# A change to a kernel

A Trainium2 kernel in raw Bass. Each change is traced through the code before it is run; then its result is given, and at the end why.

## The inputs

From the reference program:

~~~python
kernel_name = 'mk_adaln_ffn_d1_seqx_r2_9873a9'
~~~

The reference program's inputs, by name, type and shape:

~~~text
x: float32 [8, 512, 2048]
itok_B_3_7: int32 [8]
L0_cond_A: float32 [8, 2048, 16]
L0_cond_B: float32 [8, 16, 2048]
L0_ffn_weight: float32 [2048, 2048]
L0_ffn_bias: float32 [2048]
L0_ffn_gate_w: float32 [8, 2048]
L0_ffn_in_channel_scale: float32 [8, 2048]
L0_ffn_out_channel_scale: float32 [8, 2048]
~~~

## The kernel

This version passes the check below.

~~~python
from contextlib import ExitStack
import concourse.bass as bass
from concourse import mybir
P = 128
F32 = mybir.dt.float32
F16 = mybir.dt.float16
BF16 = mybir.dt.bfloat16
I32 = mybir.dt.int32
ALU = mybir.AluOpType
ACT = mybir.ActivationFunctionType
AX = mybir.AxisListType
def adaln_ffn(nc, x, ids, lora_a, lora_b, weight, bias, gate_w, ics, ocs, out):
    NB, S, H = x.shape
    NA, O, R = lora_a.shape
    E = gate_w.shape[0]
    C = H // P
    T = S // P
    QW = 512
    Q = O // QW
    CQ = C // Q
    RE = R * E
    BW = R + E
    CT = 32
    PARTS = 3
    K2 = PARTS * PARTS * E
    UN = Q * T
    WT = O // P
    HALF = C // 2
    OSB = 2
    XTB = 4
    assert CQ * CT == P and BW <= CT and XTB == CQ
    assert RE == P and NB * R == P and H == O and Q * CQ == C and CQ == T == 4 and NB == 8
    x_v = x.rearrange("b (t p) h -> b p t h", p=P)
    out_v = out.rearrange("b (t p) h -> b p t h", p=P)
    a_v = lora_a.rearrange("a (p c) r -> a p (c r)", c=C)
    w_v = weight.rearrange("(w p) h -> w p h", p=P)
    gate_v = gate_w.rearrange("e (p c) -> p e c", c=C)
    ics_v = ics.rearrange("e (p c) -> p e c", c=C)
    with ExitStack() as ctx:
        def sb(name, shape, dt):
            return ctx.enter_context(nc.sbuf_tensor(name, shape, dt))
        def ps(name, shape, dt):
            return ctx.enter_context(nc.psum_tensor(name, shape, dt))
        def sem(name):
            return ctx.enter_context(nc.semaphore(name))
        wt = sb("sign_w_T", [P, C, O], F16)
        xb = sb("x_rows", [P, 2, T, H], F32)
        bc = sb("bx_logit_weights", [P, C, NB, BW], F32)
        bcur = sb("bx_logit_weights_now", [P, 2, C, CT], F32)
        asel = sb("a_selected", [P, NB, C, R], F32)
        icss = sb("in_scale_scaled", [P, E, C], F32)
        icsb = sb("in_scale_entry", [P, E * C], F32)
        gate = sb("gate_cols", [P, E, C], F32)
        g = sb("g_parts", [P, 2, 2, C, RE], F16)
        gtmp = sb("g_full", [P, 2, CQ, RE], F32)
        m = sb("m_rows", [P, O], F32)
        xT = sb("x_T", [P, XTB, T, P], F32)
        biasb = sb("bias_rows", [P, O], F32)
        oparts = sb("out_scale_stack", [K2, O], BF16)
        pT = sb("p_T", [P, 2, T, P], F32)
        rT = sb("r_T", [K2, 2, T, P], BF16)
        work = sb("work", [P, (OSB + 2) * QW], F32)
        oscale = work[:, 0:OSB * QW].rearrange("p (n q) -> p n q", n=OSB)
        scaled = work[:, OSB * QW:(OSB + 2) * QW].rearrange("p (n q) -> p n q", n=2)
        sgn = work[:, 0:H].bitcast(F16).rearrange("p (n h) -> p n h", n=2)
        bsel = m
        acols = bc[:].rearrange("p c b w -> p (c b w)")[:, 0:C * P].rearrange("p (c n) -> p c n", c=C)
        ident = sb("ident", [P, P], F32)
        ident16 = sb("ident16", [P, P], F16)
        identb = sb("identb", [P, P], BF16)
        rw = sb("b_to_logits", [P, NB, E], F32)
        ga = sb("gate_a", [P, E], F32)
        diag = sb("batch_diag", [P, NB], F32)
        absmax = sb("absmax", [P, NB + 1], F32)
        allmax = sb("allmax", [P, NB + 1], F32)
        pow2 = sb("pow2", [P, NB + 1], F32)
        upscale = sb("upscale", [P, NB + 1], F32)
        unscale = sb("unscale", [P, NB], F32)
        unow = sb("unscale_now", [P, 2], F32)
        idrow = sb("id_row", [1, NB], I32)
        bxl = sb("bx_logits", [P, T, BW], F32)
        mx = sb("logit_max", [P, T], F32)
        ex = sb("exps", [P, T, E], F32)
        sm = sb("exp_sum", [P, T], F32)
        rs = sb("exp_sum_inv", [P, T], F32)
        rt = sb("routing", [P, T, E], F32)
        rd = sb("routing_rest", [P, T, E], F32)
        rparts = sb("routing_parts", [P, T, PARTS, PARTS, E], BF16)
        pn = sb("p_rows", [P, T, R, E], F32)
        ofull = biasb[0:E, :]
        op16 = [g[0:E, 1, 0].rearrange("p c n -> p (c n)").bitcast(BF16),
                g[0:E, 1, 1].rearrange("p c n -> p (c n)").bitcast(BF16),
                pT[0:E].rearrange("p a t n -> p (a t n)").bitcast(BF16)]
        accs = pn[:].rearrange("p t r e -> p (t r e)")
        fold = sb("tile_fold", [P, BW], F32)
        psM = ps("ps_m", [P, 2, QW], F32)
        psT = ps("ps_x_T", [P, 2, QW], F32)
        psPre = ps("ps_pre", [P, QW], F32)
        psOs = ps("ps_oscale", [P, QW], F32)
        psP = ps("ps_p_T", [P, T, P], F32)
        psS = ps("ps_small", [P, QW], F32)
        psA = psP[:].rearrange("p t n -> p (t n)")
        psB = [psM[:, 0], psM[:, 1], psT[:, 0], psT[:, 1]]
        acc = psS[:, 0:T * BW].rearrange("p (t w) -> p t w", t=T)
        psR = psS[:, QW // 2:QW].bitcast(BF16).rearrange("p (t n) -> p t n", t=T)
        psW = [psPre[:].bitcast(F16).rearrange("p (c n) -> p c n", c=HALF),
               psOs[:].bitcast(F16).rearrange("p (c n) -> p c n", c=HALF)]
        ids_in = sem("ids_in")
        gate_in = sem("gate_in")
        ics_in = sem("ics_in")
        bias_in = sem("bias_in")
        ocs_in = sem("ocs_in")
        a_in = sem("a_in")
        b_in = sem("b_in")
        w_in = [sem(f"w_in{i}") for i in range(4)]
        x_in = [[sem(f"x_in{i}_{q}") for q in range(Q)] for i in range(2)]
        stored = [[sem(f"stored{i}_{q}") for q in range(Q)] for i in range(2)]
        osplit = sem("osplit")
        ostack_in = sem("ostack_in")
        ident_ok = sem("ident_ok")
        opart_ok = sem("opart_ok")
        max_ok = sem("max_ok")
        allmax_ok = sem("allmax_ok")
        acols_ok = sem("acols_ok")
        bcur_zero = sem("bcur_zero")
        fold_ok = sem("fold_ok")
        ga_done = sem("ga_done")
        prep = sem("prep")
        rw_ok = sem("rw_ok")
        scale_ok = sem("scale_ok")
        ics_scaled = sem("ics_scaled")
        icsb_ok = sem("icsb_ok")
        bcmm_done = sem("bcmm_done")
        btr_done = sem("btr_done")
        bt_ok = sem("bt_ok")
        bc_ok = sem("bc_ok")
        sign_ok = sem("sign_ok")
        wtr_done = sem("wtr_done")
        wt_ok = sem("wt_ok")
        bcur_ok = sem("bcur_ok")
        gfull_ok = sem("gfull_ok")
        ghigh_ok = sem("ghigh_ok")
        glow_ok = sem("glow_ok")
        xtr_done = sem("xtr_done")
        xT_ok = sem("xT_ok")
        bx_done = sem("bx_done")
        acc_ok = sem("acc_ok")
        fold_done = sem("fold_done")
        m_done = sem("m_done")
        m_ok = sem("m_ok")
        chain = sem("chain")
        exp_in = sem("exp_in")
        exp_ok = sem("exp_ok")
        rp_ok = sem("rp_ok")
        pr_done = sem("pr_done")
        pT_ok = sem("pT_ok")
        rT_ok = sem("rT_ok")
        pre_done = sem("pre_done")
        os_done = sem("os_done")
        oscale_ok = sem("oscale_ok")
        mul_done = sem("mul_done")
        xbias_ok = sem("xbias_ok")
        out_ok = sem("out_ok")
        block = ctx.enter_context(nc.Block())
        UNITS = [[2 * s, 2 * s + 1] if 2 * s < C else [] for s in range(UN)]
        FOLD = C // 2
        SOFT = FOLD + 1
        PTR = SOFT + 3
        class Step:
            def __init__(self, j, par):
                self.j, self.par = j, par
            def at(self, per, c):
                if isinstance(self.j, int):
                    return per * (2 * self.j + self.par) + c
                return self.j * (2 * per) + (per * self.par + c)
            def half(self, per, c):
                return self.j * per + c
        def steps(eng, body):
            with eng.Fori(0, NB // 2 - 1) as j:
                body(Step(j, 0), True, True)
                body(Step(j, 1), True, True)
            body(Step(NB // 2 - 1, 0), True, False)
            body(Step(NB // 2 - 1, 1), False, False)
        @block.sync
        def _(sp):
            def load_x(b, par, q, who):
                return sp.dma_start(xb[:, par, :, q * QW:(q + 1) * QW],
                                    who[:, :, q * QW:(q + 1) * QW]).then_inc(x_in[par][q], 16)
            sp.dma_start(idrow[:], ids.rearrange("(a b) -> a b", a=1)).then_inc(ids_in, 16)
            sp.dma_start(icss[:], ics_v).then_inc(ics_in, 16)
            for w in range(WT):
                if w == 1:
                    sp.wait_ge(ids_in, 16)
                    for b in range(NB):
                        a = sp.value_load(idrow[0:1, b:b + 1], min_val=0, max_val=NA - 1)
                        sp.dma_start(asel[:, b].rearrange("p c r -> p (c r)"),
                                     a_v[bass.ds(a, 1)].rearrange("a p n -> (a p) n")).then_inc(a_in, 16)
                        sp.dma_start(bsel[b * R:(b + 1) * R, :],
                                     lora_b[bass.ds(a, 1)].rearrange("a r i -> (a r) i")).then_inc(b_in, 16)
                    sp.dma_start(gate[:], gate_v).then_inc(gate_in, 16)
                if w >= 4:
                    sp.wait_ge(sign_ok, w - 3)
                sp.dma_start(xb[:, 1, w % 4, :], w_v[w]).then_inc(w_in[w % 4], 16)
                if w % 4 == 1:
                    load_x(0, 0, w // 4, x_v[0])
                if w == 6:
                    sp.dma_start(ofull, ocs).then_inc(ocs_in, 16)
                if w == 10:
                    sp.wait_ge(opart_ok, 3)
                    for i in range(PARTS):
                        for jj in range(PARTS):
                            row = (i * PARTS + jj) * E
                            sp.dma_start(oparts[row:row + E, :], op16[jj]).then_inc(ostack_in, 16)
                    sp.dma_start(biasb[:], bias.rearrange("(a o) -> a o", a=1).broadcast_to([P, O])).then_inc(bias_in, 16)
            sp.wait_ge(sign_ok, WT)
            for q in range(Q):
                load_x(1, 1, q, x_v[1])
            def body(k, ahead, ahead2):
                b = k.at(1, 0)
                src_out = out_v[b] if isinstance(b, int) else out_v[bass.ds(b, 1)].rearrange("b p t h -> (b p) t h")
                def reload(q):
                    b2 = k.at(1, 2)
                    src = x_v[b2] if isinstance(b2, int) else x_v[bass.ds(b2, 1)].rearrange("b p t h -> (b p) t h")
                    sp.wait_ge(stored[k.par][q], k.half(16, 16))
                    load_x(b2, k.par, q, src)
                for q in range(Q):
                    sp.wait_ge(out_ok, k.at(UN, T * (q + 1)))
                    sp.dma_start(src_out[:, :, q * QW:(q + 1) * QW],
                                 xb[:, k.par, :, q * QW:(q + 1) * QW]).then_inc(stored[k.par][q], 16)
                    if ahead2 and q >= 1:
                        reload(q - 1)
                if ahead2:
                    reload(Q - 1)
            steps(sp, body)
            for par in range(2):
                for q in range(Q):
                    sp.wait_ge(stored[par][q], 16 * (NB // 2))
        @block.gpsimd
        def _(pool):
            nc.gpsimd.memset(ident[:], 0.0).then_inc(ident_ok, 1)
            pool.wait_ge(ident_ok, 1)
            nc.gpsimd.affine_select(out=ident[:], in_=ident[:], compare_op=ALU.not_equal, fill=1.0, base=0,
                                    pattern=[[-1, P]], channel_multiplier=1).then_inc(ident_ok, 1)
            pool.wait_ge(ident_ok, 2)
            nc.gpsimd.tensor_copy(ident16[:], ident[:]).then_inc(ident_ok, 1)
            nc.gpsimd.tensor_copy(identb[:], ident[:]).then_inc(ident_ok, 1)
            nc.gpsimd.memset(bcur[:], 0.0).then_inc(bcur_zero, 1)
            for jj in range(CQ):
                sl = slice(jj * CT, jj * CT + BW)
                if jj == 0:
                    nc.gpsimd.tensor_copy(fold[:], ident[:, sl]).then_inc(fold_ok, 1)
                else:
                    pool.wait_ge(fold_ok, jj)
                    nc.gpsimd.tensor_tensor(fold[:], fold[:], ident[:, sl], ALU.add).then_inc(fold_ok, 1)
            pool.wait_ge(max_ok, 2)
            nc.gpsimd.partition_all_reduce(allmax[:], absmax[:], P, bass.bass_isa.ReduceOp.max).then_inc(allmax_ok, 1)
            pool.wait_ge(scale_ok, 1)
            nc.gpsimd.tensor_tensor(icss[:], icss[:], upscale[:, NB:NB + 1].unsqueeze(2).broadcast_to([P, E, C]),
                                    ALU.mult).then_inc(ics_scaled, 1)
            pool.wait_ge(ics_scaled, 1)
            def scale_for(b, count, before):
                if before is not None:
                    pool.wait_ge(gfull_ok, before)
                u = upscale[:, b:b + 1] if isinstance(b, int) else upscale[:, bass.ds(b, 1)]
                nc.gpsimd.tensor_tensor(icsb[:], icss[:].rearrange("p e c -> p (e c)"), u.broadcast_to([P, E * C]),
                                        ALU.mult).then_inc(icsb_ok, 1)
                pool.wait_ge(icsb_ok, count)
            def g_full(b, par, grp, gate_count):
                a = asel[:, b] if isinstance(b, int) else asel[:, bass.ds(b, 1)].rearrange("p b c r -> p (b c) r")
                a = a[:, grp * CQ:(grp + 1) * CQ, :].unsqueeze(3).broadcast_to([P, CQ, R, E])
                for c in range(CQ):
                    cc = grp * CQ + c
                    i = nc.gpsimd.tensor_tensor(gtmp[:, grp % 2, c].rearrange("p (r e) -> p r e", e=E), a[:, c],
                                                icsb[:, cc:E * C:C].unsqueeze(1).broadcast_to([P, R, E]), ALU.mult)
                i.then_inc(gfull_ok, 1)
            def take_weights(b, par):
                src = bc[:, :, b, :] if isinstance(b, int) else bc[:, :, bass.ds(b, 1), :].rearrange("p c b w -> p c (b w)")
                nc.gpsimd.tensor_copy(bcur[:, par, :, 0:BW], src).then_inc(bcur_ok, 1)
                u = unscale[:, b:b + 1] if isinstance(b, int) else unscale[:, bass.ds(b, 1)]
                nc.gpsimd.tensor_copy(unow[:, par:par + 1], u).then_inc(bcur_ok, 1)
            for b in range(2):
                for grp in range(Q):
                    if b == 1 and grp == 0:
                        pool.wait_ge(ostack_in, 16 * K2 // E)
                    if grp == 0:
                        scale_for(b, b + 1, Q * b if b else None)
                    if 4 * b + grp >= 2:
                        pool.wait_ge(glow_ok, 4 * b + grp - 1)
                    g_full(b, b % 2, grp, None)
                    if 4 * b + grp == 1:
                        pool.wait_ge(bc_ok, 2)
                        take_weights(0, 0)
                        take_weights(1, 1)
            pool.wait_ge(bias_in, 16)
            def body(k, ahead, ahead2):
                if ahead2:
                    pool.wait_ge(bx_done, k.at(Q, Q))
                    pool.wait_ge(m_ok, k.at(Q, Q))
                    take_weights(k.at(1, 2), k.par)
                for s in range(UN):
                    q, t = divmod(s, T)
                    if s == 0:
                        pool.wait_ge(xtr_done, k.at(UN, UN))
                    xs = xb[:, k.par, t, q * QW:(q + 1) * QW]
                    nc.gpsimd.tensor_tensor(xs, xs, biasb[:, q * QW:(q + 1) * QW], ALU.add).then_inc(xbias_ok, 1)
                    if ahead2 and t == 1:
                        pool.wait_ge(glow_ok, k.at(Q, 2 * Q + q - 1))
                        if q == 0:
                            scale_for(k.at(1, 2), k.at(1, 3), k.at(Q, 2 * Q))
                        g_full(k.at(1, 2), k.par, q, None)
            steps(pool, body)
        @block.scalar
        def _(act):
            def g_high(par, grp):
                nc.scalar.activation(g[:, par, 0, grp * CQ:(grp + 1) * CQ, :], gtmp[:, grp % 2], ACT.Copy).then_inc(ghigh_ok, 1)
            def evac_x(u, count, tr, free):
                act.wait_ge(xtr_done, tr)
                if free is not None:
                    act.wait_ge(bx_done, free)
                nc.scalar.activation(xT[:, u % XTB], psT[:, u % 2, :].rearrange("p (t n) -> p t n", t=T), ACT.Copy).then_inc(xT_ok, 1)
            def evac_m(par, q, count, used):
                act.wait_ge(m_done, count)
                if used is not None:
                    act.wait_ge(pre_done, used)
                nc.scalar.activation(m[:, q * QW:(q + 1) * QW], psM[:, q % 2, :], ACT.Copy, scale=unow[:, par:par + 1]).then_inc(m_ok, 1)
            def exps(count):
                act.wait_ge(exp_in, count)
                nc.scalar.activation(ex[:], ex[:], ACT.Exp).then_inc(exp_ok, 1)
            def evac_r(par, count, used):
                act.wait_ge(pr_done, count)
                if used is not None:
                    act.wait_ge(os_done, used)
                nc.scalar.activation(rT[:, par], psR[0:K2], ACT.Copy).then_inc(rT_ok, 1)
            for w in range(WT):
                act.wait_ge(w_in[w % 4], 16 * (w // 4 + 1))
                if w >= 2:
                    act.wait_ge(wtr_done, 2 * (w - 1))
                nc.scalar.activation(sgn[:, w % 2, :], xb[:, 1, w % 4, :], ACT.Sign).then_inc(sign_ok, 1)
                if 3 <= w < 7 or w >= 8 and w < 12:
                    n = w - 3 if w < 7 else w - 4
                    act.wait_ge(gfull_ok, n + 1)
                    g_high(n // 4, n % 4)
                if w >= 3:
                    for u in range(3) if w == 3 else [w - 1]:
                        evac_x(u, None, u + 1, u // CQ if u >= XTB else None)
                if w >= 8 and w % 4 == 0:
                    if w == 8:
                        act.wait_ge(btr_done, Q)
                        act.wait_ge(bcur_ok, 4)
                    q = w // 4 - 2
                    evac_m(0, q, q + 1, None)
            evac_x(C - 1, None, C, Q - 1)
            evac_m(0, Q - 2, Q - 1, None)
            exps(1)
            evac_r(0, 1, None)
            evac_m(0, Q - 1, Q, None)
            def body(k, ahead, ahead2):
                for s in range(UN):
                    q, t = divmod(s, T)
                    act.wait_ge(os_done, k.at(UN, s + 1))
                    act.wait_ge(mul_done, k.at(UN, s + 1))
                    nc.scalar.activation(oscale[:, s % OSB, :], psOs[:], ACT.Copy).then_inc(oscale_ok, 1)
                    if ahead:
                        for u in UNITS[s]:
                            evac_x(u, None, k.at(C, C + u + 1), k.at(Q, Q + u // CQ))
                    if ahead2 and t == 2:
                        act.wait_ge(gfull_ok, k.at(Q, 2 * Q + q + 1))
                        if q == 0:
                            act.wait_ge(m_done, k.at(Q, Q))
                        g_high(k.par, q)
                    if ahead:
                        if s == SOFT:
                            exps(k.at(1, 2))
                        if s == PTR:
                            evac_r(1 - k.par, k.at(1, 2), k.at(UN, 1))
                        if t == 3:
                            evac_m(1 - k.par, q, k.at(Q, Q + q + 1), k.at(UN, s + 1))
            steps(act, body)
        @block.vector
        def _(dve):
            V = nc.vector
            def split_oscale():
                dve.wait_ge(ocs_in, 16)
                V.tensor_copy(op16[0], ofull).then_inc(opart_ok, 1)
                dve.wait_ge(opart_ok, 1)
                V.tensor_tensor(ofull, ofull, op16[0], ALU.subtract).then_inc(osplit, 1)
                dve.wait_ge(osplit, 1)
                V.tensor_copy(op16[1], ofull).then_inc(opart_ok, 1)
                dve.wait_ge(opart_ok, 2)
                V.tensor_tensor(op16[2], ofull, op16[1], ALU.subtract).then_inc(opart_ok, 1)
            def evac_w(w):
                for half in range(2):
                    dve.wait_ge(wtr_done, 2 * w + half + 1)
                    V.tensor_copy(wt[:, half * HALF:(half + 1) * HALF, w * P:(w + 1) * P], psW[half]).then_inc(wt_ok, 1)
            dve.wait_ge(ics_in, 16)
            V.tensor_reduce(absmax[:, NB:NB + 1], icss[:].rearrange("p e c -> p (e c)"), AX.X, ALU.max,
                            apply_absolute_value=True).then_inc(max_ok, 1)
            dve.wait_ge(a_in, 16 * NB)
            V.tensor_copy(acols.rearrange("p c (b r) -> p b c r", b=NB), asel[:]).then_inc(acols_ok, 1)
            V.tensor_reduce(absmax[:, 0:NB], asel[:].rearrange("p b c r -> p b (c r)"), AX.X, ALU.max,
                            apply_absolute_value=True).then_inc(max_ok, 1)
            dve.wait_ge(ident_ok, 4)
            V.tensor_reduce(diag[:], ident[:].rearrange("p (b r) -> p b r", r=R), AX.X, ALU.add).then_inc(prep, 1)
            dve.wait_ge(allmax_ok, 1)
            V.tensor_scalar(allmax[:], allmax[:], 2.0 ** -100, None, ALU.max).then_inc(prep, 1)
            dve.wait_ge(prep, 2)
            V.tensor_scalar(pow2[:].bitcast(I32), allmax[:].bitcast(I32), 0x7F800000, None,
                            ALU.bitwise_and).then_inc(prep, 1)
            dve.wait_ge(prep, 3)
            V.reciprocal(upscale[:], pow2[:]).then_inc(prep, 1)
            V.tensor_scalar(unscale[:], pow2[:, 0:NB], pow2[:, NB:NB + 1], 2.0 ** -13, ALU.mult, ALU.mult).then_inc(prep, 1)
            dve.wait_ge(prep, 4)
            V.tensor_scalar(upscale[:, 0:NB], upscale[:, 0:NB], 2.0 ** 7, None, ALU.mult).then_inc(prep, 1)
            V.tensor_scalar(upscale[:, NB:NB + 1], upscale[:, NB:NB + 1], 2.0 ** 6, None, ALU.mult).then_inc(scale_ok, 1)
            evac_w(0)
            dve.wait_ge(ga_done, 1)
            for n in range(Q):
                dve.wait_ge(btr_done, n + 1)
                V.tensor_copy(bc[:, n * CQ:(n + 1) * CQ, :, 0:R],
                              psB[n].rearrange("p (c b r) -> p c b r", c=CQ, b=NB)).then_inc(bt_ok, 1)
            V.tensor_copy(ga[:], psP[:, 0, 0:E]).then_inc(prep, 1)
            dve.wait_ge(prep, 7)
            V.tensor_tensor(rw[:], ga[:].unsqueeze(1).broadcast_to([P, NB, E]),
                            diag[:].unsqueeze(2).broadcast_to([P, NB, E]), ALU.mult).then_inc(rw_ok, 1)
            evac_w(1)
            for n in range(2):
                dve.wait_ge(bcmm_done, n + 1)
                V.tensor_copy(bc[:, n * HALF:(n + 1) * HALF, :, R:BW],
                              psM[:, n, :].rearrange("p (c b e) -> p c b e", c=HALF, b=NB)).then_inc(bc_ok, 1)
            def g_low(par, grp, count):
                dve.wait_ge(ghigh_ok, count)
                sl = slice(grp * CQ, (grp + 1) * CQ)
                V.tensor_tensor(g[:, par, 1, sl, :], gtmp[:, grp % 2], g[:, par, 0, sl, :], ALU.subtract).then_inc(glow_ok, 1)
            CH = 9
            def evac_acc(b, first):
                dve.wait_ge(bx_done, b(Q, Q))
                if not first:
                    dve.wait_ge(pr_done, b(1, 0))
                V.tensor_copy(accs, psA).then_inc(acc_ok, 1)
            def softmax(b, part):
                def link(i, c):
                    i.then_inc(chain, 1)
                    dve.wait_ge(chain, b(CH, c))
                if part == 0:
                    dve.wait_ge(fold_done, b(1, 1))
                    link(V.tensor_copy(bxl[:], acc), 1)
                    link(V.tensor_reduce(mx[:], bxl[:, :, R:BW], AX.X, ALU.max), 2)
                    V.tensor_tensor(ex[:], bxl[:, :, R:BW], mx[:].unsqueeze(2).broadcast_to([P, T, E]),
                                    ALU.subtract).then_inc(exp_in, 1)
                if part == 1:
                    dve.wait_ge(exp_ok, b(1, 1))
                    link(V.tensor_reduce(sm[:], ex[:], AX.X, ALU.add), 3)
                    link(V.reciprocal(rs[:], sm[:]), 4)
                    link(V.tensor_tensor(rt[:], ex[:], rs[:].unsqueeze(2).broadcast_to([P, T, E]), ALU.mult), 5)
                    V.tensor_tensor(pn[:], bxl[:, :, 0:R].unsqueeze(3).broadcast_to([P, T, R, E]),
                                    rt[:].unsqueeze(2).broadcast_to([P, T, R, E]), ALU.mult).then_inc(rp_ok, 1)
                if part == 2:
                    for i in range(PARTS):
                        src = rt if i == 0 else rd
                        for jj in range(PARTS):
                            ins = V.tensor_copy(rparts[:, :, i, jj, :], src[:])
                            if i == PARTS - 1:
                                if jj == PARTS - 1:
                                    ins.then_inc(rp_ok, 1)
                            elif jj == 0:
                                ins.then_inc(chain, 1)
                        if i < PARTS - 1:
                            dve.wait_ge(chain, b(CH, 6 + 2 * i))
                            link(V.tensor_tensor(rd[:], src[:], rparts[:, :, i, 0, :], ALU.subtract), 7 + 2 * i)
            def evac_p(par, count, used):
                dve.wait_ge(pr_done, count)
                if used is not None:
                    dve.wait_ge(pre_done, used)
                V.tensor_copy(pT[:, par], psP[:]).then_inc(pT_ok, 1)
            for w in range(2, WT):
                evac_w(w)
                if w == 5:
                    split_oscale()
                if 3 <= w < 7 or w >= 8 and w < 12:
                    n = w - 3 if w < 7 else w - 4
                    g_low(n // 4, n % 4, n + 1)
            fixed = lambda per, c: c
            evac_acc(fixed, True)
            softmax(fixed, 0)
            softmax(fixed, 1)
            softmax(fixed, 2)
            evac_p(0, 1, None)
            def body(k, ahead, ahead2):
                for s in range(UN):
                    q, t = divmod(s, T)
                    n = s % 2
                    if ahead and s == FOLD:
                        evac_acc(lambda per, c: k.at(per, per + c), False)
                    dve.wait_ge(pre_done, k.at(UN, s + 1))
                    dve.wait_ge(oscale_ok, k.at(UN, s + 1))
                    V.tensor_tensor(scaled[:, n], psPre[:], oscale[:, s % OSB], ALU.mult).then_inc(mul_done, 1)
                    dve.wait_ge(mul_done, k.at(UN, s + 3))
                    dve.wait_ge(xbias_ok, k.at(UN, s + 1))
                    xs = xb[:, k.par, t, q * QW:(q + 1) * QW]
                    V.tensor_tensor(xs, xs, scaled[:, n], ALU.add).then_inc(out_ok, 1)
                    if ahead2 and t == 3:
                        g_low(k.par, q, k.at(Q, 2 * Q + q + 1))
                    if ahead:
                        nxt = lambda per, c: k.at(per, per + c)
                        if SOFT <= s < SOFT + 3:
                            softmax(nxt, s - SOFT)
                        if s == PTR:
                            evac_p(1 - k.par, k.at(1, 2), k.at(UN, 1))
            for i in range(OSB):
                V.memset(mx[:, i:i + 1], 0.0).then_inc(mul_done, 1)
            steps(dve, body)
        @block.tensor
        def _(pe):
            mm = nc.tensor.matmul
            def transpose_x(u, par, loaded, free):
                if loaded is not None:
                    pe.wait_ge(x_in[par][u // CQ], loaded)
                if free is not None:
                    pe.wait_ge(xT_ok, free)
                for t in range(T):
                    i = nc.tensor.transpose(psT[:, u % 2, t * P:(t + 1) * P], xb[:, par, t, u * P:(u + 1) * P],
                                            ident[:])
                i.then_inc(xtr_done, 1)
            def product_x(grp, par, ready):
                pe.wait_ge(xT_ok, ready)
                for jj in range(CQ):
                    i = mm(psA[jj * CT:(jj + 1) * CT, :], bcur[:, par, grp * CQ + jj, :],
                           xT[:, jj].rearrange("p t n -> p (t n)"), start=(grp == 0), stop=(grp == Q - 1))
                i.then_inc(bx_done, 1)
            def fold_tiles(ready, free):
                if free is not None:
                    pe.wait_ge(rT_ok, free)
                pe.wait_ge(acc_ok, ready)
                for t in range(T):
                    i = mm(acc[:, t, :], accs[:, t * P:(t + 1) * P], fold[:], start=True, stop=True)
                i.then_inc(fold_done, 1)
            def product_m(q, t, par, free):
                if t == 0 and free is not None:
                    pe.wait_ge(m_ok, free)
                for c in range(t * CQ, (t + 1) * CQ):
                    for part in range(2):
                        i = mm(psM[:, q % 2, :], g[:, par, part, c, :], wt[:, c, q * QW:(q + 1) * QW],
                               start=(c == 0 and part == 0), stop=(c == C - 1 and part == 1))
                if t == T - 1:
                    i.then_inc(m_done, 1)
            def transpose_pr(ready):
                pe.wait_ge(rp_ok, ready)
                for t in range(T):
                    nc.tensor.transpose(psP[:, t, :], pn[:, t].rearrange("p r e -> p (r e)"), ident[:])
                for t in range(T):
                    i = nc.tensor.transpose(psR[0:K2, t, :], rparts[:, t].rearrange("p i j e -> p (i j e)"), identb[:])
                i.then_inc(pr_done, 1)
            def transpose_w(w):
                pe.wait_ge(sign_ok, w + 1)
                for half in range(2):
                    if w >= 1:
                        pe.wait_ge(wt_ok, 2 * (w - 1) + half + 1)
                    for c in range(HALF):
                        i = nc.tensor.transpose(psW[half][:, c, :],
                                                sgn[:, w % 2, half * HALF + c:H:C], ident16[:])
                    i.then_inc(wtr_done, 1)
            pe.wait_ge(ident_ok, 4)
            transpose_w(0)
            pe.wait_ge(gate_in, 16)
            pe.wait_ge(acols_ok, 1)
            for c in range(C):
                i = mm(psP[:, 0, 0:E], acols[:, c, :], gate[:, :, c], start=(c == 0), stop=(c == C - 1))
            i.then_inc(ga_done, 1)
            pe.wait_ge(b_in, 16 * NB)
            for c in range(C):
                i = nc.tensor.transpose(psB[c // CQ][:, (c % CQ) * P:(c % CQ + 1) * P], bsel[:, c * P:(c + 1) * P],
                                        ident[:])
                if c % CQ == CQ - 1:
                    i.then_inc(btr_done, 1)
            transpose_w(1)
            pe.wait_ge(rw_ok, 1)
            pe.wait_ge(bt_ok, Q)
            for c in range(C):
                i = mm(psM[:, c // HALF, (c % HALF) * NB * E:(c % HALF + 1) * NB * E], bsel[:, c * P:(c + 1) * P],
                       rw[:].rearrange("p b e -> p (b e)"), start=True, stop=True)
                if c % HALF == HALF - 1:
                    i.then_inc(bcmm_done, 1)
            transpose_w(2)
            transpose_x(0, 0, 16, None)
            transpose_x(1, 0, None, None)
            for w in range(3, WT + 4):
                if w <= WT:
                    u = w - 1
                    transpose_x(u, 0, 16 if u % CQ == 0 else None, u - 1)
                if w < WT:
                    transpose_w(w)
                if w >= 4:
                    q, t = divmod(w - 4, T)
                    if t == 0:
                        pe.wait_ge(wt_ok, 2 * w)
                        if q == 0:
                            pe.wait_ge(bc_ok, 2)
                    if q == 0:
                        pe.wait_ge(glow_ok, t + 1)
                    if w == WT + 3:
                        transpose_pr(2)
                    product_m(q, t, 0, q - 1 if q >= 2 else None)
                if w <= WT and w % CQ == 0:
                    if w == CQ:
                        pe.wait_ge(bcur_ok, 2)
                        pe.wait_ge(fold_ok, CQ)
                    product_x(w // CQ - 1, 0, w)
                if w == WT + 1:
                    fold_tiles(1, None)
            def body(k, ahead, ahead2):
                for s in range(UN):
                    q, t = divmod(s, T)
                    sl = slice(q * QW, (q + 1) * QW)
                    if s == 0:
                        pe.wait_ge(pT_ok, k.at(1, 1))
                    if t == 0:
                        pe.wait_ge(m_ok, k.at(Q, q + 1))
                    pe.wait_ge(mul_done, k.at(UN, s + 2))
                    mm(psPre[:], pT[:, k.par, t, :], m[:, sl], start=True, stop=True).then_inc(pre_done, 1)
                    if s == 0:
                        pe.wait_ge(rT_ok, k.at(1, 1))
                    mm(psOs[:], rT[:, k.par, t, :], oparts[:, sl], start=True, stop=True).then_inc(os_done, 1)
                    if ahead:
                        for u in UNITS[s]:
                            transpose_x(u, 1 - k.par,
                                        k.half(16, 16 + 16 * k.par) if u % CQ == 0 else None,
                                        k.at(C, C + u - 1))
                        if s == 0:
                            pe.wait_ge(glow_ok, k.at(Q, 2 * Q))
                            pe.wait_ge(bcur_ok, k.at(2, 4))
                        if s == FOLD:
                            fold_tiles(k.at(1, 2), None)
                        product_m(q, t, 1 - k.par, k.at(Q, Q + q - 1))
                        for u in UNITS[s]:
                            if u % CQ == CQ - 1:
                                product_x(u // CQ, 1 - k.par, k.at(C, C + u + 1))
                        if s == PTR:
                            transpose_pr(k.at(2, 4))
            pe.wait_ge(ostack_in, 16 * K2 // E)
            steps(pe, body)
_INS = ['x', 'itok_B_3_7', 'L0_cond_A', 'L0_cond_B', 'L0_ffn_weight', 'L0_ffn_bias', 'L0_ffn_gate_w',
        'L0_ffn_in_channel_scale', 'L0_ffn_out_channel_scale']
def kernel(**inputs):
    import numpy as _np
    import concourse.bacc as _bacc
    from concourse import mybir as _mybir
    from concourse.bass_utils import run_bass_kernel_spmd as _run
    nc = _bacc.Bacc("TRN2", target_bir_lowering=False, num_devices=1, dynamic_dma_scratch_size=1024)
    arrays, args = {}, []
    for name in _INS:
        a = _np.ascontiguousarray(inputs[name])
        arrays[f"in_{name}_dram"] = a
        args.append(nc.dram_tensor(f"in_{name}_dram", a.shape, _mybir.dt.from_np(a.dtype), kind="ExternalInput").ap())
    shape = inputs['x'].shape
    args.append(nc.dram_tensor("out_0_dram", shape, _mybir.dt.float32, kind="ExternalOutput").ap())
    adaln_ffn(nc, *args)
    r = _run(nc, [arrays], core_ids=[0])
    return r.results[0]["out_0_dram"]
~~~

## The check

Each version is built for the chip and then run in the instruction-level simulator with its race detector on. The run must end, and the outputs must be finite and agree with the reference within bounds. A version can fail by a data race, a semaphore race, a deadlock, NaN or inf, wrong values, a read of memory that it has not written, or a refusal by the build. The simulator fills memory that was never written with NaN and refuses most reads of bytes that still belong to an earlier tile.

## Change 1, to the kernel above

~~~diff
--- before.py
+++ after.py
@@ -78,6 +78,16 @@
         unscale = sb("unscale", [P, NB], F32)
         unow = sb("unscale_now", [P, 2], F32)
         idrow = sb("id_row", [1, NB], I32)
+        number = sb("number", [1, NB], I32)
+        numberf = sb("number_f", [1, NB], F32)
+        idf = sb("id_f", [1, NB], F32)
+        key = sb("key", [1, NB], F32)
+        pairs = sb("pairs", [1, 3, NB, NB], F32)
+        rank = sb("rank", [1, NB], F32)
+        sortedf = sb("sorted_f", [1, 2, NB], F32)
+        order = sb("order", [1, NB], I32)
+        adapter = sb("adapter", [1, NB], I32)
+        isnew = sb("is_new", [1, NB], I32)
         bxl = sb("bx_logits", [P, T, BW], F32)
         mx = sb("logit_max", [P, T], F32)
         ex = sb("exps", [P, T, E], F32)
@@ -106,6 +116,9 @@
         psW = [psPre[:].bitcast(F16).rearrange("p (c n) -> p c n", c=HALF),
                psOs[:].bitcast(F16).rearrange("p (c n) -> p c n", c=HALF)]
         ids_in = sem("ids_in")
+        number_ok = sem("number_ok")
+        sort_step = sem("sort_step")
+        order_ok = sem("order_ok")
         gate_in = sem("gate_in")
         ics_in = sem("ics_in")
         bias_in = sem("bias_in")
@@ -183,16 +196,20 @@
             body(Step(NB // 2 - 1, 1), False, False)
         @block.sync
         def _(sp):
-            def load_x(b, par, q, who):
-                return sp.dma_start(xb[:, par, :, q * QW:(q + 1) * QW],
-                                    who[:, :, q * QW:(q + 1) * QW]).then_inc(x_in[par][q], 16)
+            def entry(dram, k):
+                at = order[0:1, k:k + 1] if isinstance(k, int) else order[0:1, bass.ds(k, 1)]
+                b = sp.value_load(at, min_val=0, max_val=NB - 1)
+                return dram[bass.ds(b, 1)].rearrange("b p t h -> (b p) t h")
+            def load_x(src, par, q):
+                sp.dma_start(xb[:, par, :, q * QW:(q + 1) * QW],
+                             src[:, :, q * QW:(q + 1) * QW]).then_inc(x_in[par][q], 16)
             sp.dma_start(idrow[:], ids.rearrange("(a b) -> a b", a=1)).then_inc(ids_in, 16)
             sp.dma_start(icss[:], ics_v).then_inc(ics_in, 16)
             for w in range(WT):
                 if w == 1:
-                    sp.wait_ge(ids_in, 16)
+                    sp.wait_ge(order_ok, 3)
                     for b in range(NB):
-                        a = sp.value_load(idrow[0:1, b:b + 1], min_val=0, max_val=NA - 1)
+                        a = sp.value_load(adapter[0:1, b:b + 1], min_val=0, max_val=NA - 1)
                         sp.dma_start(asel[:, b].rearrange("p c r -> p (c r)"),
                                      a_v[bass.ds(a, 1)].rearrange("a p n -> (a p) n")).then_inc(a_in, 16)
                         sp.dma_start(bsel[b * R:(b + 1) * R, :],
@@ -201,8 +218,10 @@
                 if w >= 4:
                     sp.wait_ge(sign_ok, w - 3)
                 sp.dma_start(xb[:, 1, w % 4, :], w_v[w]).then_inc(w_in[w % 4], 16)
+                if w == 1:
+                    first = entry(x_v, 0)
                 if w % 4 == 1:
-                    load_x(0, 0, w // 4, x_v[0])
+                    load_x(first, 0, w // 4)
                 if w == 6:
                     sp.dma_start(ofull, ocs).then_inc(ocs_in, 16)
                 if w == 10:
@@ -213,19 +232,18 @@
                             sp.dma_start(oparts[row:row + E, :], op16[jj]).then_inc(ostack_in, 16)
                     sp.dma_start(biasb[:], bias.rearrange("(a o) -> a o", a=1).broadcast_to([P, O])).then_inc(bias_in, 16)
             sp.wait_ge(sign_ok, WT)
+            second = entry(x_v, 1)
             for q in range(Q):
-                load_x(1, 1, q, x_v[1])
+                load_x(second, 1, q)
             def body(k, ahead, ahead2):
-                b = k.at(1, 0)
-                src_out = out_v[b] if isinstance(b, int) else out_v[bass.ds(b, 1)].rearrange("b p t h -> (b p) t h")
+                here = entry(out_v, k.at(1, 0))
+                after = entry(x_v, k.at(1, 2)) if ahead2 else None
                 def reload(q):
-                    b2 = k.at(1, 2)
-                    src = x_v[b2] if isinstance(b2, int) else x_v[bass.ds(b2, 1)].rearrange("b p t h -> (b p) t h")
                     sp.wait_ge(stored[k.par][q], k.half(16, 16))
-                    load_x(b2, k.par, q, src)
+                    load_x(after, k.par, q)
                 for q in range(Q):
                     sp.wait_ge(out_ok, k.at(UN, T * (q + 1)))
-                    sp.dma_start(src_out[:, :, q * QW:(q + 1) * QW],
+                    sp.dma_start(here[:, :, q * QW:(q + 1) * QW],
                                  xb[:, k.par, :, q * QW:(q + 1) * QW]).then_inc(stored[k.par][q], 16)
                     if ahead2 and q >= 1:
                         reload(q - 1)
@@ -244,6 +262,7 @@
             pool.wait_ge(ident_ok, 2)
             nc.gpsimd.tensor_copy(ident16[:], ident[:]).then_inc(ident_ok, 1)
             nc.gpsimd.tensor_copy(identb[:], ident[:]).then_inc(ident_ok, 1)
+            nc.gpsimd.iota(number[:], pattern=[[1, NB]], base=0, channel_multiplier=0).then_inc(number_ok, 1)
             nc.gpsimd.memset(bcur[:], 0.0).then_inc(bcur_zero, 1)
             for jj in range(CQ):
                 sl = slice(jj * CT, jj * CT + BW)
@@ -293,16 +312,15 @@
                         take_weights(1, 1)
             pool.wait_ge(bias_in, 16)
             def body(k, ahead, ahead2):
-                if ahead2:
-                    pool.wait_ge(bx_done, k.at(Q, Q))
-                    pool.wait_ge(m_ok, k.at(Q, Q))
-                    take_weights(k.at(1, 2), k.par)
                 for s in range(UN):
                     q, t = divmod(s, T)
                     if s == 0:
                         pool.wait_ge(xtr_done, k.at(UN, UN))
                     xs = xb[:, k.par, t, q * QW:(q + 1) * QW]
                     nc.gpsimd.tensor_tensor(xs, xs, biasb[:, q * QW:(q + 1) * QW], ALU.add).then_inc(xbias_ok, 1)
+                    if ahead2 and s == 2:
+                        pool.wait_ge(oscale_ok, k.at(UN, 1))
+                        take_weights(k.at(1, 2), k.par)
                     if ahead2 and t == 1:
                         pool.wait_ge(glow_ok, k.at(Q, 2 * Q + q - 1))
                         if q == 0:
@@ -318,11 +336,8 @@
                 if free is not None:
                     act.wait_ge(bx_done, free)
                 nc.scalar.activation(xT[:, u % XTB], psT[:, u % 2, :].rearrange("p (t n) -> p t n", t=T), ACT.Copy).then_inc(xT_ok, 1)
-            def evac_m(par, q, count, used):
-                act.wait_ge(m_done, count)
-                if used is not None:
-                    act.wait_ge(pre_done, used)
-                nc.scalar.activation(m[:, q * QW:(q + 1) * QW], psM[:, q % 2, :], ACT.Copy, scale=unow[:, par:par + 1]).then_inc(m_ok, 1)
+            def evac_m(par, q):
+                return nc.scalar.activation(m[:, q * QW:(q + 1) * QW], psM[:, q % 2, :], ACT.Copy, scale=unow[:, par:par + 1])
             def exps(count):
                 act.wait_ge(exp_in, count)
                 nc.scalar.activation(ex[:], ex[:], ACT.Exp).then_inc(exp_ok, 1)
@@ -348,25 +363,30 @@
                         act.wait_ge(btr_done, Q)
                         act.wait_ge(bcur_ok, 4)
                     q = w // 4 - 2
-                    evac_m(0, q, q + 1, None)
+                    act.wait_ge(m_done, q + 1)
+                    evac_m(0, q).then_inc(m_ok, 1)
             evac_x(C - 1, None, C, Q - 1)
-            evac_m(0, Q - 2, Q - 1, None)
+            act.wait_ge(m_done, Q - 1)
+            evac_m(0, Q - 2).then_inc(m_ok, 1)
             exps(1)
             evac_r(0, 1, None)
-            evac_m(0, Q - 1, Q, None)
+            act.wait_ge(m_done, Q)
+            evac_m(0, Q - 1).then_inc(m_ok, 1)
             def body(k, ahead, ahead2):
+                if ahead:
+                    k1 = k.at(1, 1)
+                    at = isnew[0:1, k1:k1 + 1] if isinstance(k1, int) else isnew[0:1, bass.ds(k1, 1)]
+                    new = act.value_load(at, min_val=0, max_val=1)
                 for s in range(UN):
                     q, t = divmod(s, T)
+                    if ahead:
+                        for u in UNITS[s]:
+                            evac_x(u, None, k.at(C, C + u + 1), k.at(Q, Q + u // CQ))
                     act.wait_ge(os_done, k.at(UN, s + 1))
                     act.wait_ge(mul_done, k.at(UN, s + 1))
                     nc.scalar.activation(oscale[:, s % OSB, :], psOs[:], ACT.Copy).then_inc(oscale_ok, 1)
-                    if ahead:
-                        for u in UNITS[s]:
-                            evac_x(u, None, k.at(C, C + u + 1), k.at(Q, Q + u // CQ))
                     if ahead2 and t == 2:
                         act.wait_ge(gfull_ok, k.at(Q, 2 * Q + q + 1))
-                        if q == 0:
-                            act.wait_ge(m_done, k.at(Q, Q))
                         g_high(k.par, q)
                     if ahead:
                         if s == SOFT:
@@ -374,11 +394,41 @@
                         if s == PTR:
                             evac_r(1 - k.par, k.at(1, 2), k.at(UN, 1))
                         if t == 3:
-                            evac_m(1 - k.par, q, k.at(Q, Q + q + 1), k.at(UN, s + 1))
+                            with act.If(new == 1):
+                                act.wait_ge(pre_done, k.at(UN, s + 1))
+                                evac_m(1 - k.par, q)
+            act.wait_ge(order_ok, 3)
             steps(act, body)
         @block.vector
         def _(dve):
             V = nc.vector
+            def sort_entries():
+                steps_done = [0]
+                def link(i):
+                    steps_done[0] += 1
+                    i.then_inc(sort_step, 1)
+                    dve.wait_ge(sort_step, steps_done[0])
+                def along(a):
+                    return a.unsqueeze(1).broadcast_to([1, NB, NB])
+                def across(a):
+                    return a.unsqueeze(2).broadcast_to([1, NB, NB])
+                dve.wait_ge(number_ok, 1)
+                dve.wait_ge(ids_in, 16)
+                V.tensor_copy(idf[:], idrow[:])
+                link(V.tensor_copy(numberf[:], number[:]))
+                link(V.scalar_tensor_tensor(out=key[:], in0=idf[:], scalar=float(NB), in1=numberf[:],
+                                            op0=ALU.mult, op1=ALU.add))
+                link(V.tensor_tensor(pairs[:, 0], along(key[:]), across(key[:]), ALU.is_lt))
+                link(V.tensor_reduce(rank[:], pairs[:, 0], AX.X, ALU.add))
+                link(V.tensor_tensor(pairs[:, 0], along(rank[:]), across(numberf[:]), ALU.is_equal))
+                V.tensor_tensor(pairs[:, 1], pairs[:, 0], along(numberf[:]), ALU.mult)
+                link(V.tensor_tensor(pairs[:, 2], pairs[:, 0], along(idf[:]), ALU.mult))
+                link(V.tensor_reduce(sortedf[:], pairs[:, 1:3], AX.X, ALU.add))
+                V.tensor_copy(order[:], sortedf[:, 0]).then_inc(order_ok, 1)
+                V.tensor_copy(adapter[:], sortedf[:, 1]).then_inc(order_ok, 1)
+                V.tensor_tensor(isnew[:, 1:NB], sortedf[:, 1, 1:NB], sortedf[:, 1, 0:NB - 1],
+                                ALU.not_equal).then_inc(order_ok, 1)
+            sort_entries()
             def split_oscale():
                 dve.wait_ge(ocs_in, 16)
                 V.tensor_copy(op16[0], ofull).then_inc(opart_ok, 1)
@@ -534,14 +584,14 @@
                 for t in range(T):
                     i = mm(acc[:, t, :], accs[:, t * P:(t + 1) * P], fold[:], start=True, stop=True)
                 i.then_inc(fold_done, 1)
-            def product_m(q, t, par, free):
+            def product_m(q, t, par, free, tell=True):
                 if t == 0 and free is not None:
                     pe.wait_ge(m_ok, free)
                 for c in range(t * CQ, (t + 1) * CQ):
                     for part in range(2):
                         i = mm(psM[:, q % 2, :], g[:, par, part, c, :], wt[:, c, q * QW:(q + 1) * QW],
                                start=(c == 0 and part == 0), stop=(c == C - 1 and part == 1))
-                if t == T - 1:
+                if t == T - 1 and tell:
                     i.then_inc(m_done, 1)
             def transpose_pr(ready):
                 pe.wait_ge(rp_ok, ready)
@@ -608,34 +658,47 @@
                 if w == WT + 1:
                     fold_tiles(1, None)
             def body(k, ahead, ahead2):
-                for s in range(UN):
-                    q, t = divmod(s, T)
-                    sl = slice(q * QW, (q + 1) * QW)
-                    if s == 0:
-                        pe.wait_ge(pT_ok, k.at(1, 1))
-                    if t == 0:
-                        pe.wait_ge(m_ok, k.at(Q, q + 1))
-                    pe.wait_ge(mul_done, k.at(UN, s + 2))
-                    mm(psPre[:], pT[:, k.par, t, :], m[:, sl], start=True, stop=True).then_inc(pre_done, 1)
-                    if s == 0:
-                        pe.wait_ge(rT_ok, k.at(1, 1))
-                    mm(psOs[:], rT[:, k.par, t, :], oparts[:, sl], start=True, stop=True).then_inc(os_done, 1)
-                    if ahead:
-                        for u in UNITS[s]:
-                            transpose_x(u, 1 - k.par,
-                                        k.half(16, 16 + 16 * k.par) if u % CQ == 0 else None,
-                                        k.at(C, C + u - 1))
+                def slots(make_m):
+                    for s in range(UN):
+                        q, t = divmod(s, T)
+                        sl = slice(q * QW, (q + 1) * QW)
+                        if ahead:
+                            for u in UNITS[s]:
+                                transpose_x(u, 1 - k.par,
+                                            k.half(16, 16 + 16 * k.par) if u % CQ == 0 else None,
+                                            k.at(C, C + u - 1))
+                            if s == FOLD:
+                                fold_tiles(k.at(1, 2), None)
+                            if make_m:
+                                if s == 0:
+                                    pe.wait_ge(glow_ok, k.at(Q, 2 * Q))
+                                product_m(q, t, 1 - k.par, None, False)
                         if s == 0:
-                            pe.wait_ge(glow_ok, k.at(Q, 2 * Q))
-                            pe.wait_ge(bcur_ok, k.at(2, 4))
-                        if s == FOLD:
-                            fold_tiles(k.at(1, 2), None)
-                        product_m(q, t, 1 - k.par, k.at(Q, Q + q - 1))
-                        for u in UNITS[s]:
-                            if u % CQ == CQ - 1:
-                                product_x(u // CQ, 1 - k.par, k.at(C, C + u + 1))
-                        if s == PTR:
+                            pe.wait_ge(pT_ok, k.at(1, 1))
+                            pe.wait_ge(rT_ok, k.at(1, 1))
+                        pe.wait_ge(mul_done, k.at(UN, s + 2))
+                        mm(psPre[:], pT[:, k.par, t, :], m[:, sl], start=True, stop=True).then_inc(pre_done, 1)
+                        mm(psOs[:], rT[:, k.par, t, :], oparts[:, sl], start=True, stop=True).then_inc(os_done, 1)
+                        if ahead:
+                            for u in UNITS[s]:
+                                if u == CQ - 1:
+                                    pe.wait_ge(bcur_ok, k.at(2, 4))
+                                if u % CQ == CQ - 1:
+                                    product_x(u // CQ, 1 - k.par, k.at(C, C + u + 1))
+                        if ahead and s == PTR:
                             transpose_pr(k.at(2, 4))
+                if ahead:
+                    k1 = k.at(1, 1)
+                    at = isnew[0:1, k1:k1 + 1] if isinstance(k1, int) else isnew[0:1, bass.ds(k1, 1)]
+                    new = pe.value_load(at, min_val=0, max_val=1)
+                    with pe.If(new == 1):
+                        slots(True)
+                    with pe.Else():
+                        slots(False)
+                else:
+                    slots(False)
+            pe.wait_ge(m_ok, Q)
+            pe.wait_ge(order_ok, 3)
             pe.wait_ge(ostack_in, 16 * K2 // E)
             steps(pe, body)
 _INS = ['x', 'itok_B_3_7', 'L0_cond_A', 'L0_cond_B', 'L0_ffn_weight', 'L0_ffn_bias', 'L0_ffn_gate_w',
~~~

### Trace

1. Hunks in order.
 - SBUF: ten one-partition tiles (`number` to `isnew`; `pairs` is [1,3,8,8]).
 - Semaphores: `number_ok`, `sort_step`, `order_ok`.
 - Sync: `entry()` picks the batch through `order`; adapters come from `adapter`; `load_x` takes a source.
 - Pool: an `iota` into `number`; `take_weights` moves to s == 2 behind `oscale_ok`; its `bx_done` and `m_ok` waits go.
 - Scalar: `evac_m` loses its waits and, in the loop, its `m_ok`; it sits in `act.If(new == 1)`; `evac_x` moves before the `os_done` wait; the `m_done` wait before `g_high` goes.
 - Vector: `sort_entries` at the head.
 - Tensor: `slots(True/False)` under If/Else; `m_ok`, `m_done` leave the loop; transposes and `product_m` precede the slot's `psPre` matmul.

2. Shapes and space. RE = 128 and NB*R = 128 give R = 16, E = 8. T = 4; C = 16, H = O = 2048, Q = 4, UN = 16. Bytes per partition: wt 65536, xb 65536, bc 12288, bcur 4096, asel 8192, icss+icsb+gate 1536, g 16384, gtmp 4096, m 8192, xT 8192, biasb 8192, oparts 4096, pT 4096, rT 2048, work 8192: 220672. Identities 1024; rw to idrow 536; softmax tiles with rparts 1392; pn 2048; fold 96: 225768. The new tiles take 8*32 + 768 + 64 = 1088, giving 226856. The limit is 229376, less the 1024 scratch that the builder call asks for, about 223 KiB. About 1,300 bytes remain, and rounding each small tile to 32 bytes costs under 200. It fits.

3. Is the sort right, and is every byte written first? `number` comes from Pool's iota, waited by `number_ok` 1; `idrow` by `ids_in` 16. `key = 8*id + number` is distinct. `pairs[i,j] = key[j] < key[i]`, and the sum over j is rank[i]. Next, `pairs[p,j] = rank[j] == p`, so the two products summed over j give batch number and id at position p. `sortedf` is [1,2,8], matching the reduce of [1,2,8,8]. Every dependent pair has a `link` between. Where only the second of two writers increments, the strict FIFO of VectorE covers the first. Overwriting `pairs[:,0]` follows the linked reduce. All values are exact small integers. `isnew[0]` is never written; readers use k1 = 1 to 7 only.

4. Readers of the sorted tiles: sync waits `order_ok` 3 before its first `value_load`; ACT and PE wait 3 before `steps`. One engine supplies the three increments, so 3 means all. Start-up cycle? DVE needs ids and iota, neither of which waits on DVE. Closed.

5. Data mapping. `asel[b]`, `bsel` rows, `bc`, `upscale` and `unscale` are all indexed by sorted position; x and out both go through `order`. Positions hold a permutation, so out rows are each stored once.

6. Is m complete without `m_done`? ACT at slot 4q+3 waits `pre_done` 16k+4q+4. PE issues `product_m(q,3)` ahead of that slot's `psPre` matmul. The Trainium skill's TensorE page states that matmuls start and complete in program order, so the whole group is in PSUM, and the old m columns have been read. RAW and WAR both close on `act.wait_ge(pre_done, k.at(UN, s + 1))`.

7. May PE overwrite psM before ACT reads it? Bank 0, q = 0 evacuated after slot 3; next start at slot 8, before slot 8's own wait. The last wait, slot 7, is `mul_done` 16k+9: two memsets plus muls of slots 0–6. Mul 6 waited `oscale_ok` 16k+7, issued by ACT after the slot 3 evacuation, and ACT is FIFO. Across entries: q = 2 evacuated at slot 11, bank 0 restarted at next slot 0; the last wait was slot 15, covering mul 14. q = 3 evacuated at slot 15, bank 1 restarted at next slot 4; slot 3's wait covers mul 2 of the new entry, whose oscale is later than that evacuation. First trip: `pe.wait_ge(m_ok, Q)`. Closed.

8. Does `psPre` read finished m? Next slot 0 waits mul 15, thus oscale 15, after q = 0..2 evacuations. q = 3 is read at slot 12, whose wait covers mul 11. Closed.

9. Pool's moved `take_weights` overwrites bcur[par k] and unow[par k]. `oscale_ok` 16k+1 means PE finished slot 0's psOs of entry k, after all `product_x` of entry k in body k-1; and ACT's last `evac_m` of entry k preceded that oscale. Both old waits are replaced. The fresh values: PE's `bcur_ok` 2k+4 at slot 1 needs entries through k+1, supplied in body k-1 or the prologue. ACT's unow read follows `pre_done` of slot 3, issued after that wait, in either branch.

10. The removed wait at `g_high`: entry k's `product_m` ran in body k-1, and ACT already waited `os_done` 16k+3 before g_high at slot 2. `g_low` follows `ghigh_ok`. For the new product, `glow_ok` 4k+8 covers entry k+1. If skipped, no g is read.

11. Deadlock from the reordering? Body k slot 0: PE transposes u = 0, 1 needing x of entry k+1, reloaded in sync's body k-1, which needs only stores of k-1. ACT evacuates u = 0, 1 with `bx_done` 4k+4, already reached; then os, oscale, mul. Slot 1: u = 2, 3, then product_x(0). Slot 2: evac u = 4 needs `bx_done` 4k+5, from PE slot 1, which needs mul 0. No cycle. Slot 8: fold_tiles now before psPre 8 needs `acc_ok` k+2; DVE runs `evac_acc` before waiting pre_done of slot 8, and product_x(3) came at slot 7. Slot 12: transpose_pr stays after the matmuls, while `rp_ok` comes at DVE slot 11. `glow_ok` 4k+8 at slot 0 comes from DVE slot 15 of body k-1, fed by ACT slot 14 and Pool slot 13. Closed.

12. Do If and Else leave equal counts? Both emit the same xtr, bx, fold, pr, pre and os increments; only `m_done` would differ and `tell` is False. ACT's If holds no increment. With new = 0, m remains from the same adapter already scaled, and g depends only on adapter, so values agree. The last body has neither ahead nor a load of isnew[8].

13. Other banks: psA is rewritten at slot 1 after `pT_ok` at slot 0; psS at slot 8 after `rT_ok` at slot 0. psOs and psPre keep the `mul_done` guard.

14. Legality: `value_load` of an SBUF word at a loop-dependent offset, on SP, ACT and PE, and If/Else inside Fori: the Trainium skill does not say. Nothing printed contradicts them.

15. Weighing: no fault was found. The riskiest new access is PE's write of psM without `m_ok`, closed by `pe.wait_ge(mul_done, k.at(UN, s + 2))` through oscale_ok and ACT's FIFO. The remaining doubt is builder handling of dynamic loads and branches. The forecast is a pass.

Verdict before the run: it passes the check (chance of passing: 81 in 100).

### Result

The version passed the check.

## Why change 1 passed

A near version deadlocked:

~~~text
DeadlockException: Deadlock detected!
simulate(): machine quiescent with 21 timeline(s) still parked — deadlock:
  Core 0: ACT waits for PE, PE waits for ACT.
  The program has branches, so an instruction said to be still to come may never run.
  Core 0: ACT is stuck at I-1156 (EventSemaphore, just before kernel.py:384): os_done (Sem171) is 1 and must be >= 2. PE I-3234 (Matmult, kernel.py:686) adds 1 on each pass of its loop, and PE is stuck in that loop at I-3619; 111 more instructions would add to it.
[cut]
~~~

From that version to this one:

~~~diff
--- before.py
+++ after.py
@@ -380,10 +380,10 @@
                 for s in range(UN):
                     q, t = divmod(s, T)
+                    if ahead:
+                        for u in UNITS[s]:
+                            evac_x(u, None, k.at(C, C + u + 1), k.at(Q, Q + u // CQ))
                     act.wait_ge(os_done, k.at(UN, s + 1))
                     act.wait_ge(mul_done, k.at(UN, s + 1))
                     nc.scalar.activation(oscale[:, s % OSB, :], psOs[:], ACT.Copy).then_inc(oscale_ok, 1)
-                    if ahead:
-                        for u in UNITS[s]:
-                            evac_x(u, None, k.at(C, C + u + 1), k.at(Q, Q + u // CQ))
                     if ahead2 and t == 2:
                         act.wait_ge(gfull_ok, k.at(Q, 2 * Q + q + 1))
@@ -674,9 +674,4 @@
                                     pe.wait_ge(glow_ok, k.at(Q, 2 * Q))
                                 product_m(q, t, 1 - k.par, None, False)
-                            for u in UNITS[s]:
-                                if u == CQ - 1:
-                                    pe.wait_ge(bcur_ok, k.at(2, 4))
-                                if u % CQ == CQ - 1:
-                                    product_x(u // CQ, 1 - k.par, k.at(C, C + u + 1))
                         if s == 0:
                             pe.wait_ge(pT_ok, k.at(1, 1))
@@ -685,4 +680,10 @@
                         mm(psPre[:], pT[:, k.par, t, :], m[:, sl], start=True, stop=True).then_inc(pre_done, 1)
                         mm(psOs[:], rT[:, k.par, t, :], oparts[:, sl], start=True, stop=True).then_inc(os_done, 1)
+                        if ahead:
+                            for u in UNITS[s]:
+                                if u == CQ - 1:
+                                    pe.wait_ge(bcur_ok, k.at(2, 4))
+                                if u % CQ == CQ - 1:
+                                    product_x(u // CQ, 1 - k.par, k.at(C, C + u + 1))
                         if ahead and s == PTR:
                             transpose_pr(k.at(2, 4))
~~~

The easiest place to break is body 0, slot 1, where ACT and PE each need the other. `product_x(0)` waits `xT_ok` 20 (`C + u + 1`, C = 16, u = 3). The prologue gives 16 and slot 0's two evacuations make 18, so u = 2 and 3 must be evacuated.

In the near version PE ran `product_x` before slot 1's `psPre` and `psOs` matmuls. ACT's `act.wait_ge(os_done, k.at(UN, s + 1))` stood before those evacuations. ACT waited for PE's second `os_done`; PE waited for ACT's evacuations. The message fits: `os_done` "is 1 and must be >= 2", ACT and PE waiting on each other. It does not name the wait at I-3619; that wait is likely the `xT_ok` one.

This version changes both sides. `evac_x` precedes ACT's `os_done` wait, and `product_x` follows `mm(psOs[:], ...)`. From the code, either move alone breaks this cycle (not run): the slot's transposes need only `xT_ok` from the slot before, and u = 4 needs `bx_done` 5, which slot 1 supplies.

The rule comes from the code: a queue's wait holds back everything after it, so an increment that the other engine needs before it can meet that wait must not sit behind it.

The trace in hindsight. The forecast was right. Step 11 decided it: it put u = 2, 3 before `product_x(0)` in slot 1, without naming the queue, and found no cycle, which is the point where the near version hung. Step 15 ranked the psM overwrite as riskiest instead; that guard is sound, but the near run shows the slot 1 order was also a real risk.

The SBUF total of 226856, the `mul_done` counts of steps 7 and 8 and the semaphore values of steps 9 to 11 recount.

Step 14 left the branches and dynamic loads open, and step 2 guessed at the rounding of small tiles. The pass settles these for the build and the simulator; it settles nothing about the chip.

To carry over. When work that waits for another engine is moved ahead of a matmul whose increment that engine awaits, list both queues in order for the first slots and check that the two awaited increments do not each stand behind the wait for the other.
